# A change to a kernel

A Trainium2 kernel in Tile. Each change is traced through the code before it is run; then its result is given, and at the end why.

## The inputs

From the reference program:

~~~python
kernel_name = 'mk_adj_ffn_d1_adj_512_3b07e3'
def setup_inputs(seed: int = 0):
    np.random.seed(seed)
    _w = jnp.asarray
    def _rec_inputs():
        import jax
        import jax.numpy as jnp
        _gk = jax.random.key(seed)
        x = -0.0005207 + 1.001 * jax.random.normal(jax.random.fold_in(_gk, 1), (4096, 512), jnp.float32)
        _w = (1.0 + jnp.arange(4096, dtype=jnp.float32)) ** -0.5
        _w = _w / _w.mean()
        _pij = jnp.clip(0.00390625 * _w[:, None] * _w[None, :], 0.0, 1.0)
        _a = jax.random.uniform(jax.random.fold_in(_gk, 2), (4096, 4096)) < _pij
        _af = _a.astype(jnp.float32)
        adj = _af
        return x, adj
    x, adj = _rec_inputs()
    def _L0_gnn_setup():
        import jax, jax.numpy as jnp
        import numpy as np
        N = 4096
        INPUT_DIM = 512
        KEY_DIM = 64
        OUT_DIM = 512
        N_HEADS = 8
        IDENTITY_BIAS = 0.01
        MASK_VAL = 1e+16
        def _xavier(key, shape, gain=np.sqrt(2.0)):
            std = gain * np.sqrt(2.0 / (shape[-2] + shape[-1]))
            return jax.random.normal(key, shape, dtype=jnp.float32) * np.float32(std)
        key = jax.random.key(seed)
        kx, ka, kk, kq, kv, ko = jax.random.split(key, 6)
        node_matrix = jax.random.normal(kx, (N, INPUT_DIM), dtype=jnp.float32)
        adjacency_matrix = jax.random.bernoulli(ka, 0.01, (N, N)).astype(jnp.float32)
        Wks = _xavier(kk, (N_HEADS, INPUT_DIM, KEY_DIM))
        Wqs = _xavier(kq, (N_HEADS, INPUT_DIM, KEY_DIM))
        Wvs = _xavier(kv, (N_HEADS, INPUT_DIM, KEY_DIM))
        Wo = _xavier(ko, (N_HEADS, KEY_DIM, OUT_DIM))
        return {'node_matrix': node_matrix, 'adjacency_matrix': adjacency_matrix, 'Wks': Wks, 'Wqs': Wqs, 'Wvs': Wvs, 'Wo': Wo}
    _L0_gnn_all = _L0_gnn_setup()
    _L0_gnn_in = {k: v for k, v in _L0_gnn_all.items() if k in ('Wks', 'Wqs', 'Wvs', 'Wo', )}
    del _L0_gnn_all
    def _L0_ffn_setup():
        import jax, jax.numpy as jnp
        import numpy as np
        B, T, D = (4, 2048, 512)
        E, H, K = (8, 512, 2)
        key = jax.random.key(seed)
        ks = jax.random.split(key, 8)
        s_in = 1.0 / np.sqrt(D)
        s_h = 1.0 / np.sqrt(H)
        return {'x': jax.random.normal(ks[0], (B, T, D), dtype=jnp.float32), 'Wg': jax.random.uniform(ks[1], (D, E), jnp.float32, -s_in, s_in), 'bg': jax.random.uniform(ks[2], (E,), jnp.float32, -s_in, s_in), 'W1': jax.random.uniform(ks[3], (E, D, H), jnp.float32, -s_in, s_in), 'b1': jax.random.uniform(ks[4], (E, H), jnp.float32, -s_in, s_in), 'W2': jax.random.uniform(ks[5], (E, H, H), jnp.float32, -s_h, s_h), 'b2': jax.random.uniform(ks[6], (E, H), jnp.float32, -s_h, s_h)}
    _L0_ffn_all = _L0_ffn_setup()
    _L0_ffn_in = {k: v for k, v in _L0_ffn_all.items() if k in ('Wg', 'bg', 'W1', 'b1', 'W2', 'b2', )}
    del _L0_ffn_all
    return {
        "x": x,
        "adj": adj,
        "L0_gnn_Wks": _L0_gnn_in["Wks"],
        "L0_gnn_Wqs": _L0_gnn_in["Wqs"],
        "L0_gnn_Wvs": _L0_gnn_in["Wvs"],
        "L0_gnn_Wo": _L0_gnn_in["Wo"],
        "L0_ffn_Wg": _L0_ffn_in["Wg"],
        "L0_ffn_bg": _L0_ffn_in["bg"],
        "L0_ffn_W1": _L0_ffn_in["W1"],
        "L0_ffn_b1": _L0_ffn_in["b1"],
        "L0_ffn_W2": _L0_ffn_in["W2"],
        "L0_ffn_b2": _L0_ffn_in["b2"],
    }
~~~

## The kernel

This version passes the check below. Parts that the changes do not touch are left out, as marked.

~~~python
import math
from contextlib import ExitStack
import concourse.bass as bass
import concourse.tile as tile
from concourse import mybir
from concourse.bass import ts
from concourse.masks import make_identity
from concourse._compat import with_exitstack
F32 = mybir.dt.float32
BF16 = mybir.dt.bfloat16
I32 = mybir.dt.int32
I16 = mybir.dt.int16
# ... lines 13 to 15 left out
PSUM = bass.MemoryType.PSUM
DRAM = bass.MemoryType.DRAM
P = 128
EPS = 1e-5
IDENTITY_BIAS = 0.01
MASK_VAL = 1e16
LISTED = [
# ... lines 23 to 51 left out
):
    nc = tc.nc
    N, D = x.shape
    H, KD = Wo.shape[0], Wo.shape[1]
    E, _, HID = W1.shape
    DC = D // P
    HC = HID // P
    NT = N // P
    TB = 512
    NTB = N // TB
    TPB = TB // P
    NP = H * KD // P
    KV = 2 * H * KD
# ... lines 65 to 69 left out
    W = D + 4
    listed = [min(n, NT) for n in LISTED]
    QH = P // 2
    halves = [(min(a, n), min(b, n)) for a, b, n in zip(FIRST_ALONE, SECOND_FROM, listed)]
# ... lines 74 to 78 left out
    at = [sum(listed[:i]) for i in range(NT + 1)]
    const = ctx.enter_context(tc.tile_pool(name="const", bufs=1))
    dram = ctx.enter_context(tc.tile_pool(name="dram", bufs=1, space=DRAM))
    qT_d = dram.tile([P, NP, N], F32, name="qT_d")
    kT_d = dram.tile([P, NP, N], F32, name="kT_d")
# ... lines 84 to 87 left out
    ident = const.tile([P, P], F32, name="ident")
    make_identity(nc, ident)
# ... lines 90 to 99 left out
    key_of = const.tile([P, at[NT]], I32, name="key_of")
    mask_of = const.tile([P, at[NT]], I32, name="mask_of")
    longer = const.tile([P, 3, NT], F32, name="longer")
    fine = const.tile([P, NT, 2], F32, name="fine")
    wo = const.tile([P, NP, D], F32, name="wo")
# ... lines 105 to 109 left out
    nc.vector.tensor_copy(gather4, ident[:, :E])
    for r in range(1, 4):
        nc.vector.tensor_add(gather4, gather4, ident[:, r * Q4 : r * Q4 + E])
# ... lines 113 to 115 left out
    before = const.tile([P, E, E], F32, name="before")
# ... lines 117 to 122 left out
    ids = const.tile([P, NT], F32, name="ids")
    nc.gpsimd.iota(ids, pattern=[[P, NT]], base=0, channel_multiplier=1,
# ... lines 125 to 130 left out
    full = const.tile([P, NT], F32, name="full")
    nc.gpsimd.iota(full, pattern=[[P, NT]], base=0, channel_multiplier=0,
# ... lines 133 to 144 left out
    def inverse_root(mv):
# ... lines 146 to 150 left out
        for _ in range(3):
# ... lines 152 to 157 left out
    def transposed(psum, dst, src, name, tag="pt"):
        pt = psum.tile([P, DC, P], F32, tag=tag, name=f"pt_{name}")
        for c in range(DC):
            nc.tensor.transpose(pt[:, c, :], src[:, ts(c, P)], ident)
        nc.scalar.copy(dst, pt)
    AHEAD = 9
    items = [(i, c) for i in range(NT) for c in range(-1, listed[i])]
    q_in, kv, mask = {}, {}, {}
    packed = {}
    packed_d = dram.tile([NT * max(listed), P, P], F32, name="packed_d")
    packed_h = dram.tile([NT * max(listed), P, QH], F32, name="packed_h")
    waiting = []
    def load_q(i):
        q_in[i] = q_two[i % 2]
        for r in range(2):
            rows = slice(r * KD, (r + 1) * KD)
            nc.sync.dma_start(out=q_in[i][rows, :, r, :], in_=qT_d[rows, :, ts(i, P)])
# ... lines 175 to 179 left out
    def gather_mask(m, i, c):
        if half_of(i, c) is None:
            gather(m, adjT_rows, mask_of, i, c)
        else:
            gather(m[:, :QH], adjT_halves, mask_of, i, c)
    def packed_at(i, c):
        return (packed_d if half_of(i, c) is None else packed_h)[packed[i, c]]
    def mask_part(m, i, c):
        return m if half_of(i, c) is None else m[:, :QH]
    def fetch(n):
        i, c = items[n]
        kv[n] = kvp.tile([P, KV], F32, tag="kv", name=f"kv_{i}_{c}")
        mask[n] = kvp.tile([P, P], F32, tag="mask", name=f"mask_{i}_{c}")
        if c < 0:
            nc.sync.dma_start(out=kv[n], in_=kv_d[ts(i, P), :])
            nc.sync.dma_start(out=mask[n], in_=adjT[i, ts(i, P), :])
            return
        gather(kv[n], kv_d, key_of, i, c)
# ... lines 198 to 201 left out
        if waiting and n % 3 == 0:
            waiting.pop(0)[1]()
    C = N // P
    G = 4
# ... lines 206 to 209 left out
    with tc.tile_pool(name="wqkv", bufs=1) as wp, tc.tile_pool(name="p1", bufs=3) as work, tc.tile_pool(
        name="p1b", bufs=2
    ) as block, tc.tile_pool(name="lists", bufs=2) as lp, tc.tile_pool(
        name="ps1t", bufs=2, space=PSUM
    ) as ps_t, tc.tile_pool(name="ps1", bufs=3, space=PSUM) as ps, tc.tile_pool(
        name="ps1a", bufs=1, space=PSUM
    ) as ps_a, tc.tile_pool(
        name="ps1l", bufs=2, space=PSUM
    ) as ps_l, tc.manual_schedule():
        w = {n: wp.tile([P, DC, H * KD], F32, name=f"w{n}") for n in "kvq"}
        xts = {}
        def load_x1(i):
            xts[i] = work.tile([P, D], F32, tag="xt", bufs=6, name=f"xt_{i}")
            nc.sync.dma_start(out=xts[i], in_=x[ts(i, P), :])
        for i in range(TPB):
            load_x1(i)
        for n, src, queue in (("k", Wks, nc.scalar), ("v", Wvs, nc.scalar), ("q", Wqs, nc.sync)):
            for c in range(DC):
                queue.dma_start(out=w[n][:, c], in_=src[ts(c, P), :])
# ... lines 229 to 233 left out
        one_f = lp.tile([P, NT], F32, bufs=1, name="one_f")
# ... lines 235 to 247 left out
        other = lp.tile([P, NT], F32, bufs=1, name="other")
        part = lp.tile([P, NT], F32, bufs=1, name="part")
        nc.gpsimd.affine_select(
            out=other, in_=one_f, pattern=[[-P // NT, NT]], compare_op=ALU.is_ge,
            fill=0.0, base=0, channel_multiplier=1,
        )
        nc.gpsimd.affine_select(
            out=part, in_=one_f, pattern=[[P // NT, NT]], compare_op=ALU.is_gt,
            fill=0.0, base=P // NT, channel_multiplier=-1,
        )
        slots = lp.tile([P, max(listed) * P], I16, bufs=1, name="slots")
        nc.gpsimd.iota(slots, pattern=[[1, max(listed) * P]], base=0, channel_multiplier=0)
        slot_of = lp.tile([P, NT], F32, bufs=1, name="slot_of")
        nc.gpsimd.iota(slot_of, pattern=[[P, NT]], base=P, channel_multiplier=1,
                       allow_small_or_imprecise_dtypes=True)
        room = lp.tile([P, 3, NT], F32, bufs=1, name="room")
        for i in range(NT):
            for k, n in enumerate(halves[i] + (listed[i],)):
                nc.gpsimd.memset(room[:, k, i : i + 1], float(n * P))
        again_c = lp.tile([P, 3, G, C], F32, bufs=1, name="again_c")
        def list_constants():
            nc.vector.tensor_sub(step, ident, step)
# ... lines 270 to 276 left out
            for k in range(KV // D):
                nc.sync.dma_start(out=kv_d[N : N + 1, ts(k, D)], in_=blank[:1, :D])
# ... lines 279 to 282 left out
        def neighbours(i):
            g, j = divmod(i, G)
            if j == 0:
                flags[g] = lp.tile([P, 2, G, C], F32, tag="flags", name=f"flags_{g}")
            nc.vector.tensor_reduce(
                flags[g][:, :, j, :], adj_in.pop(i).rearrange("p c (h q) -> p h c q", h=2),
                axis=AX.X, op=ALU.max,
            )
        def count_1(g):
            f = flags.pop(g)
            parts = lp.tile([P, 3, G, C], F32, tag="parts", bufs=1, name=f"parts_{g}")
            nc.vector.tensor_mul(
                f, f,
                other[:, ts(g, G)].unsqueeze(1).unsqueeze(3).to_broadcast([P, 2, G, C]),
            )
            nc.vector.tensor_mul(parts[:, 1], f[:, 0], f[:, 1])
            nc.vector.tensor_sub(
                parts[:, 0::2], f, parts[:, 1].unsqueeze(1).to_broadcast([P, 2, G, C])
            )
            upto = lp.tile([P, 3, G, C], F32, tag="upto", bufs=1, name=f"upto_{g}")
            nc.vector.tensor_tensor_scan(
                upto.rearrange("p k j c -> p (k j c)"), again_c.rearrange("p k j c -> p (k j c)"),
                parts.rearrange("p k j c -> p (k j c)"), initial=0.0, op0=ALU.mult, op1=ALU.add,
            )
            x_g = lp.tile([P, 3, G, NX], BF16, tag="x", name=f"x_{g}")
            nc.vector.tensor_copy(x_g[:, :, :, :C], upto)
            row_x[g] = x_g
        def count_2(g):
            x_g = row_x[g]
            pb = ps_a.tile([P, 2, 3, G], F32, tag="a", name=f"pb_{g}")
            nc.tensor.matmul(
                pb[:, 0], below, x_g[:, :, :, C - 1], start=True, stop=False,
                skip_group_check=True,
            )
            for k in range(3):
                n = x_g[:, k, :, C - 1].unsqueeze(1)
                nc.tensor.matmul(
                    pb[:, 1, k:], ones, n.to_broadcast([P, 3 - k, G]), start=False,
                    stop=(k == 2), skip_group_check=True,
                )
                if k < 2:
                    nc.tensor.matmul(
                        pb[:, 0, k + 1 :], ones, n.to_broadcast([P, 2 - k, G]), start=False,
                        stop=(k == 1), skip_group_check=True,
                    )
            base[g] = pb
        def count_3(g):
            x_g, pb = row_x[g], base[g]
            b = lp.tile([P, 3, G], F32, tag="base", name=f"base_{g}")
            nc.vector.tensor_copy(b, pb[:, 0])
            nc.vector.tensor_tensor(
                longer[:, 0, ts(g, G)], pb[:, 1, 0], room[:, 0, ts(g, G)], op=ALU.is_lt
            )
            nc.vector.tensor_tensor(
                longer[:, 1:, ts(g, G)], pb[:, 1, 1:], room[:, 1:, ts(g, G)], op=ALU.is_gt
            )
            most = lp.tile([P, 3, G, NT], F32, tag="most", bufs=1, name=f"most_{g}")
            nc.vector.tensor_tensor(
                most, b.unsqueeze(3).to_broadcast([P, 3, G, NT]),
                full.unsqueeze(1).unsqueeze(1).to_broadcast([P, 3, G, NT]), op=ALU.is_ge,
            )
            hi = lp.tile([P, 3, G], F32, tag="hi", name=f"hi_{g}")
            nc.vector.tensor_reduce(hi, most, axis=AX.X, op=ALU.add)
            lo = lp.tile([P, 3, G], F32, tag="lo", name=f"lo_{g}")
# ... lines 347 to 349 left out
            nc.vector.tensor_copy(
                x_g[:, :, :, C + 2], number.unsqueeze(1).to_broadcast([P, 3, G])
            )
            past_b = lp.tile([P, 3, G], F32, tag="past_b", name=f"past_b_{g}")
            nc.vector.tensor_scalar(past_b, b, -1.0, 0.5, op0=ALU.mult, op1=ALU.add)
            base[g] = past_b
        def steps(g):
            x_g = row_x[g]
            pd = ps_a.tile([P, 3, G, NX], F32, tag="a", name=f"pd_{g}")
            nc.tensor.matmul(pd, step, x_g, start=True, stop=False, skip_group_check=True)
            nc.tensor.matmul(
                pd[:, 0], top, x_g[:, 2], start=False, stop=False, skip_group_check=True
            )
            nc.tensor.matmul(
                pd[:, 1:], corner, x_g[:, :2], start=False, stop=True, skip_group_check=True
            )
            pe = ps_l.tile([P, 2, G, NX], F32, tag="l", name=f"pe_{g}")
            nc.tensor.matmul(pe, around, x_g[:, 0::2], start=True, stop=True)
            dx = lp.tile([P, 5, G, NX], BF16, tag="dx", name=f"dx_{g}")
            nc.scalar.mul(dx[:, :3], pd, 0.5)
            nc.scalar.mul(dx[:, 3:], pe, 0.5)
            row_x[g] = dx
        def ranges(i):
            a, b = halves[i]
            return [(0, b), (a, b), (a, listed[i])]
        def begun(i):
            g, j = divmod(i, G)
            for k, (t0, t1) in enumerate(ranges(i)):
                if t0 == t1:
                    continue
                started[i, k] = lp.tile(
                    [P, (t1 - t0) * P], BF16, tag=f"started{k}_{i % 2}", bufs=1,
                    name=f"started_{i}_{k}",
                )
                nc.scalar.activation(
                    started[i, k], slots[:, t0 * P : t1 * P], AF.Sign,
                    bias=base[g][:, k, j : j + 1],
                )
        def chunks(i):
            return [(t0, min(CHUNK, listed[i] - t0)) for t0 in range(0, listed[i], CHUNK)]
        def list_rows(i, k):
            g, j = divmod(i, G)
            t0, m = chunks(i)[k]
            pr = ps_l.tile([P, CHUNK, NX], F32, tag="l", name=f"pr_{i}_{t0}")
            for t in range(m):
                h = half_of(i, t0 + t)
                of = [(0, 3)] if h == 0 else [(2, 4)] if h == 1 else [(0, 0), (1, 1), (2, 2)]
                for n, (q, r) in enumerate(of):
                    s = ts(t0 + t - ranges(i)[q][0], P)
# ... lines 399 to 403 left out
        def list_keys(i, k):
            t0, m = chunks(i)[k]
            pr = rows_of.pop((i, k))
            within = lp.tile([P, m], F32, tag="within", name=f"within_{i}_{t0}")
            nc.vector.scalar_tensor_tensor(
                within, pr[:, :m, C], -float(P), slot_of[:, t0 : t0 + m],
                op0=ALU.mult, op1=ALU.add,
            )
            nc.vector.tensor_sub(within, within, pr[:, :m, C + 1])
            past = lp.tile([P, m, C], F32, tag="past", name=f"past_{i}_{t0}")
            nc.vector.tensor_tensor(
                past, pr[:, :m, :C], within.unsqueeze(2).to_broadcast([P, m, C]),
                op=ALU.is_le,
            )
            key = lp.tile([P, m], F32, tag="key", name=f"key_{i}_{t0}")
            nc.vector.tensor_reduce(key, past, axis=AX.X, op=ALU.add)
            to = slice(at[i] + t0, at[i] + t0 + m)
            nc.vector.scalar_tensor_tensor(
                key, pr[:, :m, C + 2], float(C), key, op0=ALU.mult, op1=ALU.add
            )
            nc.vector.tensor_copy(key_of[:, to], key)
            a, b = halves[i]
            for h, u0, u1 in ((0, 0, a), (None, a, b), (1, b, listed[i])):
                u0, u1 = max(u0, t0), min(u1, t0 + m)
                if u0 < u1:
                    u = slice(at[i] + u0, at[i] + u1)
                    k = key[:, u0 - t0 : u1 - t0]
                    if h is None:
                        nc.gpsimd.tensor_scalar_add(mask_of[:, u], k, float(i * (N + 1)))
                    else:
                        nc.gpsimd.tensor_scalar(
                            mask_of[:, u], k, 2.0, float(2 * i * (N + 1) + h),
                            op0=ALU.mult, op1=ALU.add,
                        )
        mvs, xns, xTs = {}, {}, {}
        def tokens_1(i):
            b, t = divmod(i, TPB)
            if t == 0:
                mvs[b] = block.tile([P, TPB, 4], F32, tag="mv", name=f"mv_{b}")
            mean_var(work, mvs[b][:, t], xts[i], f"a{i}")
            if b == 0 and t == 0:
                inverse_root(mvs[b][:, :1])
            elif t == TPB - 1:
                inverse_root(mvs[b][:, int(b == 0) :])
        def tokens_2(i):
            b, t = divmod(i, TPB)
            xns[i] = work.tile([P, D], F32, tag="xn", name=f"xn_{i}")
            normalize(xns[i], xts.pop(i), mvs[b][:, t])
        def tokens_3(i):
            b, t = divmod(i, TPB)
# ... lines 454 to 493 stand in the diff
            for s, n in enumerate("kv"):
                pv = ps.tile([P, H * KD], F32, tag="mm", name=f"p{n}_{i}")
                for c in range(DC):
                    nc.tensor.matmul(
                        pv, xTs[b][:, c, ts(t, P)], w[n][:, c, :],
                        start=(c == 0), stop=(c == DC - 1),
                    )
                nc.scalar.copy(row[:, s], pv)
            nc.sync.dma_start(out=kv_d[ts(i, P), :], in_=row.rearrange("p s d -> p (s d)"))
        def project_q(b, p, qT):
            pq = ps.tile([P, TB], F32, tag="mm", name=f"pq_{b}_{p}")
            for c in range(DC):
                nc.tensor.matmul(
                    pq, w["q"][:, c, ts(p, P)], xTs[b][:, c, :],
                    start=(c == 0), stop=(c == DC - 1),
                )
            nc.scalar.mul(qT[:, p, :], pq, KD ** -0.5)
# ... lines 511 to 515 left out
        for t in range(1, TPB):
            tokens_2(t)
            tokens_3(t)
        for t in range(TPB):
            load_x1(TPB + t)
        list_constants()
        nc.sync.dma_start(out=out[N : N + P, :], in_=blank[:, :D])
        ready = []
        def pack():
            i, c = ready.pop(0)
            m = work.tile([P, P], F32, tag="mask", bufs=5, name=f"pm_{i}_{c}")
            gather_mask(m, i, c)
# ... lines 528 to 542 stand in the diff
                    if s < 4:
                        tokens_1(nxt + s)
                    else:
                        tokens_2(nxt + s - 4)
                        if b + 2 < NTB:
                            load_x1(nxt + TPB + s - 4)
                if s < 4:
                    project_kv(b, s)
                else:
                    if s == 4:
                        qT = block.tile([P, NP, TB], F32, tag="qT", name=f"qT_{b}")
                    project_q(b, s - 4, qT)
                    if s == 7:
# ... lines 556 to 564 stand in the diff
                    q_cm = tc.tile_pool(name="q", bufs=1, side="right")
                    qp = q_cm.__enter__()
                    q_two = [qp.tile([P, NP, 2, P], F32, name=f"q_{k}") for k in range(2)]
                    for t in q_two:
                        for r in range(2):
                            rows = slice(r * KD, (r + 1) * KD)
                            nc.gpsimd.memset(t[rows, :, 1 - r, :], 0.0)
                    load_q(0)
                    fetch(0)
            if u == 8 * NTB - 4:
                for n in range(1, AHEAD):
# ... lines 576 to 587 stand in the diff
    def gate_0(pt, row):
        for c in range(DC):
            nc.tensor.transpose(pt[:, c, :], row[:, ts(c, P)], ident)
    def gate_1(i, xT, psum, tag):
        pg = psum.tile([P, P], F32, tag=tag, name=f"pg_{i}")
        for c in range(DC):
            nc.tensor.matmul(
                pg[c * Q4 : (c + 1) * Q4], wg[:, c, :], xT[:, c, :], start=True, stop=True,
                tile_position=(0, c * Q4),
            )
        return pg
    def gate_2(i, pg, pool):
        l4 = pool.tile([P, P], F32, tag="l4", name=f"l4_{i}")
        nc.scalar.copy(l4, pg)
# ... lines 602 to 611 left out
        same = pool.tile([P, m, E, E], F32, tag="same", bufs=1, name=f"same_{name}")
        nc.vector.tensor_tensor(same, other, own, op=ALU.is_equal)
# ... lines 614 to 641 left out
    def route_3(m, l, rank, pp, rows, pool, name):
# ... lines 643 to 653 left out
        slot = pool.tile([P, m, 2], F32, tag="slot", name=f"slot_{name}")
        nc.vector.tensor_mul(is_k, is_k, place.unsqueeze(2).to_broadcast([P, m, 2, E]))
        nc.vector.tensor_reduce(slot, is_k, axis=AX.X, op=ALU.add)
# ... lines 657 to 660 left out
        nc.scalar.activation(less, less, AF.Exp)
# ... lines 662 to 664 left out
        nc.vector.tensor_mul(rows[:, :, D + 1], less, more)
        nc.vector.tensor_sub(rows[:, :, D + 2], more, rows[:, :, D + 1])
        nc.vector.tensor_copy(rows[:, :, D + 3], slot[:, :, 0])
        return slot_i
    scatters = []
    def route_4(rows, slot_i, j, k, at_once=False):
        s = nc.gpsimd.indirect_dma_start(
            out=xs_d, out_offset=bass.IndirectOffsetOnAxis(ap=slot_i[:, j, k : k + 1], axis=0),
            in_=rows[:, j, :], in_offset=None,
        )
        for t in scatters[: len(scatters) - at_once]:
            tc.declare_no_dep(s.ins, t.ins, reason="other rows")
        scatters.append(s)
    why = "computed from counts that sum to 2 N"
    def finish_routing(pool, psum, blank):
# ... lines 680 to 683 left out
        more = pool.tile([P, E, NT], F32, name="more")
        nc.vector.tensor_tensor(
            more, many.unsqueeze(2).to_broadcast([P, E, NT]),
            full.unsqueeze(1).to_broadcast([P, E, NT]), op=ALU.is_gt,
# ... lines 688 to 718 left out
        for e in range(E):
# ... lines 720 to 724 left out
            for t in scatters:
                tc.declare_no_dep(s.ins, t.ins, reason="other rows")
            scatters.append(s)
# ... lines 728 to 730 left out
    GROUPS = [4] * (NT // 4 - 1) + [2, 1, 1]
    with tc.tile_pool(name="p2a", bufs=2) as two, tc.tile_pool(
        name="p2o", bufs=1
    ) as single, tc.tile_pool(name="p3", bufs=2) as small, tc.tile_pool(
        name="ps_s", bufs=3, space=PSUM
    ) as ps_s, tc.tile_pool(name="ps_o", bufs=1, space=PSUM) as ps_o, tc.tile_pool(
        name="ps_k", bufs=1, space=PSUM
    ) as ps_k, tc.tile_pool(name="ps_e", bufs=2, space=PSUM) as ps_e:
# ... lines 739 to 742 left out
        ones32 = single.tile([P, Q4], F32, name="ones32")
        nc.vector.memset(ones32, 1.0)
        eye_d = single.tile([P, P], F32, name="eye_d")
        nc.vector.tensor_scalar_mul(eye_d, ident, DIAG)
        half_q = single.tile([P, 2, Q4], F32, name="half_q")
        nc.vector.memset(half_q, 0.0)
        spread = single.tile([P, NP, P], F32, name="spread")
# ... lines 750 to 752 left out
        for p in range(NP):
            u, j = divmod(p, 2)
            for r in range(2):
                row = (2 * u + r) * Q4 + j * Q4 // 2
                nc.vector.tensor_copy(
                    spread[:, p, r * KD : (r + 1) * KD],
                    ident[:, row : row + 1].to_broadcast([P, KD]),
                )
        x_in, kT, es, po, acc = {}, {}, {}, {}, {}
        group_of, groups = {}, []
        for m in GROUPS:
            i0 = sum(GROUPS[: len(groups)])
            groups.append((i0, m))
            for i in range(i0, i0 + m):
                group_of[i] = len(groups) - 1
        def load_x(i):
            x_in[i] = two.tile(
                [P, D], F32, tag="last" if i == NT - 1 else "xt", bufs=1, name=f"xr_{i}"
            )
# ... lines 772 to 781 stand in the diff
        def scores(n):
            i, c = items[n]
# ... lines 784 to 800 stand in the diff
            else:
                e = work.tile([P, H, P], F32, tag="e", name=f"e_{i}_{c}")
# ... lines 803 to 814 stand in the diff
            if c < 0:
                nc.vector.tensor_max(m, m, eye_d)
            m = mask_part(m, i, c)
            nc.vector.tensor_mul(e, e, m.unsqueeze(1).to_broadcast(e.shape))
        def values(n):
# ... lines 820 to 836 stand in the diff
                nc.vector.tensor_add(acc[i][:, :, q], acc[i][:, :, q], e)
        osb, sums, rinv, rb, py, mv, row, lg, x2T, l4 = ({} for _ in range(10))
        ranks, slots_i = {}, {}
# ... lines 840 to 851 stand in the diff
            j = i - i0
            if k == 1:
                sums[i] = ps_e.tile([P, P], F32, tag="e", name=f"sums_{i}")
                a = acc.pop(i)
                for t in range(2):
                    for q in range(4):
                        u, r = divmod(q, 2)
                        nc.tensor.matmul(
                            sums[i][q * Q4 : (q + 1) * Q4], half_q[:, t],
                            a[:, 2 * (2 * u + t) + r, :], start=(t == 0), stop=(t == 1),
                            tile_position=(0, q * Q4), skip_group_check=True,
                        )
            if k == 2:
                rinv[i] = single.tile([P, P], F32, tag="rinv", name=f"rinv_{i}")
                nc.vector.reciprocal(rinv[i], sums[i])
                test = single.tile([P, P], F32, tag="test", name=f"test_{i}")
                nc.scalar.activation(test, sums.pop(i), AF.Copy, accum_out=fine[:, i, 0:1])
            if k == 3:
                rb[i] = ps_e.tile([P, NP, P], F32, tag="e", name=f"rb_{i}")
                for p in range(NP):
                    nc.tensor.matmul(rb[i][:, p], spread[:, p], rinv[i], start=True, stop=True)
                test = single.tile([P, P], F32, tag="test", name=f"test2_{i}")
                nc.scalar.activation(test, rinv.pop(i), AF.Copy, accum_out=fine[:, i, 1:2])
            if k == 4:
                nc.vector.tensor_mul(osb[i], osb[i], rb.pop(i))
            if k == 5:
                py[i] = ps_e.tile([P, D], F32, tag="e", name=f"py_{i}")
                o = osb.pop(i)
                for p in range(NP):
                    nc.tensor.matmul(
                        py[i], o[:, p, :], wo[:, p, :], start=(p == 0), stop=(p == NP - 1)
                    )
            if k == 6:
                if j == 0:
                    while waiting and waiting[0][0] < g - 1:
                        waiting.pop(0)[1](True)
                    row[g] = small.tile(
                        [P, m, W], F32, tag=f"rows{m}", bufs=1 if m == 2 else 2, name=f"rows_{g}"
# ... lines 890 to 896 left out
                nc.vector.tensor_add(y, x_in[i], py.pop(i))
                nc.sync.dma_start(out=out[ts(i, P), :], in_=y)
# ... lines 899 to 901 left out
                if m > 1:
                    x_in.pop(i)
        def route(g):
            i0, m = groups[g]
            def norm(j):
                y = row[g][:, j, :D]
                normalize(y, y if m > 1 else x_in.pop(i0), mv[g][:, j])
# ... lines 909 to 911 left out
            def turn_x(j):
                pt = ps_e.tile([P, DC, P], F32, tag="e", name=f"pt_b{i0 + j}")
                gate_0(pt, row[g][:, j, :D])
                def then():
                    x2T[j] = single.tile([P, DC, P], F32, tag="x2T", name=f"x2T_{i0 + j}")
                    nc.scalar.copy(x2T[j], pt)
                return then
            def product(j):
                pg = gate_1(i0 + j, x2T.pop(j), ps_e, "e")
                def then():
                    l4[j] = gate_2(i0 + j, pg, single)
                return then
            def logits(j):
                pl = gate_3(i0 + j, l4.pop(j), ps_e, "e")
                def then():
                    nc.vector.tensor_add(lg[g][:, j], pl, bg_sb)
                    if j + 1 < m:
                        norm(j + 1)
                return then
            def rank():
                ranks[g] = route_1(m, lg[g], small, f"{g}")
            def place():
                r, chosen, counts = ranks.pop(g)
                pp = route_2(m, chosen, counts, ps_e, "e", f"{g}")
                def then():
                    slots_i[g] = route_3(m, lg.pop(g), r, pp, row[g], small, f"{g}")
                    for t in range(m):
                        for s in range(2):
                            waiting.append((g, lambda at_once=False, t=t, s=s: route_4(
                                row[g], slots_i[g], t, s, at_once)))
                return then
            todo = [start]
            for j in range(m):
                todo += [lambda j=j: turn_x(j), lambda j=j: product(j), lambda j=j: logits(j)]
            return todo + [rank, place]
        left = []
        def begin():
            while first_of_step:
                first_of_step.pop(0)()
        def later(n):
# ... lines 952 to 955 left out
            if jobs and not busy:
                then = jobs.pop(0)()
                if then:
                    first_of_step.append(then)
# ... lines 960 to 963 left out
            masked(n)
        loads = [(e, c) for e in range(E) for c in range(DC)]
        for n, (i, c) in enumerate(items):
            begin()
            if n + AHEAD < len(items):
                fetch(n + AHEAD)
            if c == 2 and i + 1 < NT:
                load_q(i + 1)
            if c == min(7, listed[i] - 1):
                load_x(i)
            if n >= 56 and n % 7 == 0 and loads:
# ... lines 975 to 981 stand in the diff
                scores(n + 2)
            values(n)
            later(n)
            if n + 2 < len(items):
# ... lines 986 to 992 stand in the diff
        w2_cm = tc.tile_pool(name="w2", bufs=1, side="right")
        w2p = w2_cm.__enter__()
        w2 = w2p.tile([P, E, HC, D], F32, name="w2")
        for e in range(E):
            nc.sync.dma_start(out=w2[:, e], in_=W2[e].rearrange("(c p) f -> p c f", p=P))
        order.__exit__(None, None, None)
        n = len(items)
        while n <= len(items) + LAST or jobs or first_of_step:
            begin()
            later(n)
            while waiting:
                waiting.pop(0)[1]()
            n += 1
        bad = small.tile([P, NT, 5], F32, name="bad")
# ... lines 1007 to 1017 left out
    with tc.tile_pool(name="end", bufs=1) as pool, tc.tile_pool(
# ... lines 1019 to 1024 left out
    with tc.If(again > 0):
        with tc.tile_pool(name="g0", bufs=1) as one, tc.tile_pool(
            name="g0t", bufs=1, space=PSUM
        ) as ps_t, tc.For_i(0, N, P) as t0:
            k = one.tile([P, D], F32, name="gkr")
            nc.sync.dma_start(out=k, in_=kv_d[bass.ds(t0, P), : H * KD])
            kt = one.tile([P, NP, P], F32, name="gkT")
            transposed(ps_t, kt, k, "gk")
            nc.sync.dma_start(out=kT_d[:, :, bass.ds(t0, P)], in_=kt)
        v_d = kv_d[:N, H * KD :].rearrange("(c p) d -> p c d", p=P)
        with tc.tile_pool(name="g1", bufs=1) as one, tc.tile_pool(
            name="g2", bufs=2
        ) as work, tc.tile_pool(name="gs", bufs=2, space=PSUM) as ps_s, tc.tile_pool(
            name="gt", bufs=2, space=PSUM
        ) as ps_t, tc.tile_pool(name="go", bufs=1, space=PSUM) as ps_o, tc.tile_pool(
            name="ge", bufs=1, space=PSUM
        ) as ps_e, tc.For_i(0, N, P) as t0:
            q = one.tile([P, NP, P], F32, name="gq")
# ... lines 1043 to 1045 left out
            po = ps_o.tile([P, H, KD], F32, name="gpo")
            rinv = one.tile([P, H], F32, name="grinv")
            for h in range(H):
                pr, r0 = divmod(h * KD, P)
# ... lines 1050 to 1052 left out
                nc.vector.tensor_max(d, d, ident)
                nc.vector.tensor_scalar(s, s, -1.0, MASK_VAL, op0=ALU.add, op1=ALU.mult)
                nc.vector.scalar_tensor_tensor(
                    d, ident, IDENTITY_BIAS, d, op0=ALU.mult, op1=ALU.add
                )
                top = None
                for j in range(N // TB):
                    k = work.tile([P, TB], F32, tag="gk", name=f"gk_{h}_{j}")
                    nc.sync.dma_start(out=k, in_=kT_d[:, pr, ts(j, TB)])
                    pss = ps_s.tile([P, TB], F32, tag="s", name=f"gps_{h}_{j}")
                    nc.tensor.matmul(
                        pss, q[r0 : r0 + KD, pr, :], k[r0 : r0 + KD, :],
                        start=True, stop=True,
                    )
                    new = work.tile([P, 1], F32, tag=f"top{j}", name=f"gtop_{h}_{j}")
                    nc.vector.tensor_tensor_reduce(
                        out=s[:, ts(j, TB)], in0=pss, in1=s[:, ts(j, TB)], scale=1.0,
                        scalar=-3.0e38 if top is None else top,
# ... lines 1071 to 1076 left out
                nc.scalar.activation(s, s, AF.Exp, bias=neg, accum_out=total)
                nc.vector.reciprocal(rinv[:, h : h + 1], total)
                for g in range(NT // TPB):
                    vh = work.tile([P, TPB, KD], F32, tag="gv", name=f"gv_{h}_{g}")
                    nc.sync.dma_start(out=vh, in_=v_d[:, ts(g, TPB), ts(h, KD)])
                    pt = ps_t.tile([P, TPB, P], F32, tag="t", name=f"gpt_{h}_{g}")
                    for j in range(TPB):
                        nc.tensor.transpose(pt[:, j, :], s[:, ts(g * TPB + j, P)], ident)
                    sT = work.tile([P, TPB, P], F32, tag="sT", name=f"gsT_{h}_{g}")
                    nc.vector.tensor_copy(sT, pt)
                    for j in range(TPB):
                        m = g * TPB + j
                        nc.tensor.matmul(
                            po[:, h, :], sT[:, j, :], vh[:, j, :],
                            start=(m == 0), stop=(m == NT - 1),
                        )
            o = one.tile([P, H, KD], F32, name="go")
            nc.vector.tensor_mul(o, po, rinv.unsqueeze(2).to_broadcast([P, H, KD]))
            oT = one.tile([P, NP, P], F32, name="goT")
            transposed(ps_e, oT, o.rearrange("p h k -> p (h k)"), "go")
            py = ps_e.tile([P, D], F32, tag="y", name="gpy")
            for c in range(NP):
                nc.tensor.matmul(
                    py, oT[:, c, :], wo[:, c, :], start=(c == 0), stop=(c == NP - 1)
# ... lines 1101 to 1105 left out
        with tc.tile_pool(name="g3", bufs=1) as one, tc.tile_pool(
            name="g3p", bufs=1, space=PSUM
        ) as psum:
            now = one.tile([P, 1], F32, name="gnow")
            nc.vector.tensor_copy(now, number)
            with tc.For_i(0, N, P) as t0:
                xt = one.tile([P, D], F32, name="gx2")
                nc.sync.dma_start(out=xt, in_=out[bass.ds(t0, P), :])
                rows = one.tile([P, 1, W], F32, name="grows")
                nc.vector.tensor_copy(rows[:, :, D].bitcast(I32), now)
                nc.vector.tensor_scalar_add(now, now, float(P))
# ... lines 1117 to 1119 left out
                normalize(rows[:, 0, :D], xt, m[:, 0])
                xT = one.tile([P, DC, P], F32, name="gx2T")
                transposed(psum, xT, rows[:, 0, :D], "g", "a")
# ... lines 1123 to 1127 left out
                slot_i = route_3(1, l, rank, pp, rows, one, "g")
                for k in range(2):
                    scatters.clear()
                    route_4(rows, slot_i, 0, k)
            scatters.clear()
        with tc.tile_pool(name="g4", bufs=1) as pool, tc.tile_pool(
# ... lines 1134 to 1136 left out
    with tc.tile_pool(name="p4", bufs=2) as work, tc.tile_pool(
        name="ps_x", bufs=2, space=PSUM
    ) as ps_x, tc.tile_pool(name="ps_h", bufs=2, space=PSUM) as ps_h, tc.tile_pool(
        name="ps_t", bufs=2, space=PSUM
    ) as ps_t, tc.tile_pool(name="ps_y", bufs=2, space=PSUM) as ps_y:
        rows, es, xTs, bs, hs, hTs = {}, {}, {}, {}, {}, {}
        def fetch(b):
# ... lines 1144 to 1156 left out
            rows[b], es[b], bs[b] = r, e, bb
        def turn(b):
            xT = work.tile([P, DC, P], F32, tag="xT", name=f"xT4_{b}")
            transposed(ps_x, xT, rows[b], f"e{b}")
# ... lines 1161 to 1172 left out
        def turn_hidden(b):
            pt = ps_t.tile([P, HC, P], F32, tag="t", name=f"pht_{b}")
            for c in range(HC):
                nc.tensor.transpose(pt[:, c, :], hs[b][:, ts(c, P)], ident)
# ... lines 1177 to 1179 left out
        def second(b):
            r = rows[b]
# ... lines 1182 to 1227 left out
def kernel(**inputs):
# ... lines 1229 to 1240 left out
    for name in _INS:
        a = _np.ascontiguousarray(inputs[name])
        arrays[f"in_{name}_dram"] = a
        args.append(
            nc.dram_tensor(
# ... lines 1246 to 1248 left out
    for i, (shape, dtype) in enumerate(_OUTS):
        dt = _mybir.dt.from_np(_np.dtype(dtype))
        args.append(nc.dram_tensor(f"out_{i}_dram", shape, dt, kind="ExternalOutput").ap())
# ... lines 1252 to 1255 left out
~~~

## The check

Each version is built for the chip and then run in the instruction-level simulator with its race detector on. The run must end, and the outputs must be finite and agree with the reference within bounds. A version can fail by a data race, a semaphore race, a deadlock, NaN or inf, wrong values, a read of memory that it has not written, or a refusal by the build. The simulator fills memory that was never written with NaN and refuses most reads of bytes that still belong to an earlier tile. Tile gives a tile its slot at its first write; tiles of one tag take their slots in the order in which the code first writes them, while other ready work may be reordered; a deadlock over slots is found when the kernel is built.

## Change 1, to the kernel above

~~~diff
--- before.py
+++ after.py
@@ -454,40 +454,30 @@
             if t == 0:
                 xTs[b] = block.tile([P, DC, TB], F32, tag="xT", name=f"xT_{b}")
             transposed(ps_t, xTs[b][:, :, ts(t, P)], xns.pop(i), f"a{i}")
-        def lists_at(g, s):
+        def lists_of(g):
             def rows(i):
                 for k in range(len(chunks(i))):
                     list_rows(i, k)
-                    if k:
-                        list_keys(i, k - 1)
+                    if k + 1 < len(chunks(i)):
+                        list_keys(i, k)
             def keys(i):
                 list_keys(i, len(chunks(i)) - 1)
             i = g * G
-            if s == 0:
-                count_1(g)
-                return [lambda: count_2(g)]
-            if s == 1:
+            def counted():
                 count_3(g)
                 begun(i)
-                return [lambda: steps(g)]
-            if s == 2:
-                begun(i + 1)
-                return []
-            if s == 3:
-                return [lambda: rows(i)]
-            if s == 4:
-                keys(i)
-                begun(i + 2)
-                return [lambda: rows(i + 1)]
-            if s == 5:
-                keys(i + 1)
-                begun(i + 3)
-                return [lambda: rows(i + 2)]
-            if s == 6:
-                keys(i + 2)
-                return [lambda: rows(i + 3)]
-            keys(i + 3)
-            return []
+            yield lambda: count_1(g), None
+            yield None, lambda: count_2(g)
+            yield counted, None
+            yield lambda: begun(i + 1), lambda: steps(g)
+            yield None, None
+            for j in range(G):
+                yield None, lambda: rows(i + j)
+                def then():
+                    keys(i + j)
+                    if j + 2 < G:
+                        begun(i + j + 2)
+                yield then, None
         def project_kv(b, t):
             i = b * TPB + t
             row = work.tile([P, 2, H * KD], F32, tag="kv", name=f"kv_{i}")
@@ -528,15 +518,33 @@
             packed[i, c] = len(packed)
             nc.sync.dma_start(out=packed_at(i, c), in_=mask_part(m, i, c))
         load_at = {13 * i // 8: i for i in range(NT)}
-        lists_from = {13 * (g * G + G - 1) // 8 + 3: g for g in range(NTB)}
+        lists_from = {13 * (g * G + G - 1) // 8 + 4: g for g in range(NTB)}
+        lists = []
         for u in range(8 * NTB + 1):
             b, s = divmod(u, 8)
             if u in load_at:
                 load_adj(load_at[u])
             due = []
-            for k in range(8):
-                if u - k in lists_from:
-                    due += lists_at(lists_from[u - k], k)
+            if u in lists_from:
+                lists.append((lists_from[u], lists_of(lists_from[u])))
+            for _ in range(1 if u < 8 * NTB - 10 else 2):
+                for g, todo in list(lists):
+                    now = next(todo, None)
+                    if now is None:
+                        lists.remove((g, todo))
+                        ready += [
+                            (i, c) for i in range(g * G, g * G + G) for c in range(listed[i])
+                            if c % 5 in (1, 3)
+                        ]
+                        continue
+                    if now[0]:
+                        now[0]()
+                    if now[1]:
+                        due.append(now[1])
+                if u >= 8 * NTB - 10:
+                    for f in due:
+                        f()
+                    due = []
             nxt = (b + 1) * TPB
             if b < NTB:
                 if b + 1 < NTB:
@@ -556,9 +564,9 @@
                         nc.sync.dma_start(out=qT_d[:, :, ts(b, TB)], in_=qT)
                 if b + 1 < NTB and s >= 4:
                     tokens_3(nxt + s - 4)
-            if u - 2 in load_at:
-                neighbours(load_at[u - 2])
-                if load_at[u - 2] == NT - 1:
+            if u - 3 in load_at:
+                neighbours(load_at[u - 3])
+                if load_at[u - 3] == NT - 1:
                     ap_cm.__exit__(None, None, None)
                     kv_cm = tc.tile_pool(name="kv", bufs=AHEAD + 1, side="right")
                     kvp = kv_cm.__enter__()
@@ -576,12 +584,6 @@
                     fetch(n)
             for f in due:
                 f()
-            if u - 8 in lists_from:
-                g = lists_from[u - 8]
-                ready += [
-                    (i, c) for i in range(g * G, g * G + G) for c in range(listed[i])
-                    if c % 5 in (1, 3)
-                ]
             if u < 8 * NTB - 4:
                 for _ in range(min(3, len(ready))):
                     pack()
@@ -772,10 +774,17 @@
             nc.sync.dma_start(out=x_in[i], in_=x[ts(i, P), :])
         def turn(n):
             kT[n] = work.tile([P, NP, P], F32, tag="kT", bufs=3, name=f"kT_{n}")
-            pk = ps_k.tile([P, NP, P], F32, tag="k", name=f"pk_{n}")
+            pk = ps_k.tile([P, 2, TB], F32, tag="k", name=f"pk_{n}")
             for p in range(NP):
-                nc.tensor.transpose(pk[:, p, :], kv[n][:, ts(p, P)], ident)
-            nc.scalar.copy(kT[n], pk)
+                for r in range(2):
+                    half = slice(r * KD, (r + 1) * KD)
+                    nc.tensor.transpose(
+                        pk[:, r, ts(p, KD)], kv[n][half, ts(p, P)], ident[half, half]
+                    )
+            nc.scalar.copy(
+                kT[n].rearrange("k p (r j) -> k r p j", r=2),
+                pk[:, :, : NP * KD].rearrange("k r (p j) -> k r p j", p=NP),
+            )
         def queries(i, c):
             h = half_of(i, c)
             return slice(0, P) if h is None else ts(h, QH)
@@ -784,17 +793,6 @@
             full = half_of(i, c) is None
             q = queries(i, c)
             k = kT.pop(n)
-            s = []
-            for p in range(NP):
-                if p == 0 or full and p == NP // 2:
-                    s.append(ps_s.tile(
-                        [P, NP // 2, 2, P] if full else [P, NP, 2, QH], F32, tag="s",
-                        name=f"s{p}_{i}_{c}",
-                    ))
-                nc.tensor.matmul(
-                    s[-1][:, p - (len(s) - 1) * NP // 2], k[:, p, :], q_in[i][:, p, :, q],
-                    start=True, stop=True,
-                )
             if c < 0:
                 e = two.tile([P, H, P], F32, tag="acc", name=f"acc_{i}")
                 acc[i] = e
@@ -803,12 +801,29 @@
                 if not full:
                     e = e.rearrange("p h q -> p (h q)")[:, : H * QH]
                     e = e.rearrange("p (h q) -> p h q", h=H)
-            m = H // len(s)
-            for j, t in enumerate(s):
-                nc.scalar.activation(
-                    e[:, j * m : (j + 1) * m], t.rearrange("p a r q -> p (a r) q"), AF.Exp
-                )
             es[n] = e
+            if full:
+                s = [
+                    ps_s.tile([P, NP, P], F32, tag="s", name=f"s{r}_{i}_{c}") for r in range(2)
+                ]
+                for p in range(NP):
+                    for r in range(2):
+                        rows = slice(r * KD, (r + 1) * KD)
+                        nc.tensor.matmul(
+                            s[r][:, p, :], k[rows, p, :], q_in[i][rows, p, r, :],
+                            start=True, stop=True,
+                        )
+                for r in range(2):
+                    nc.scalar.activation(
+                        e.rearrange("p (a r) q -> p r a q", r=2)[:, r], s[r], AF.Exp
+                    )
+            else:
+                s = ps_s.tile([P, NP, 2, QH], F32, tag="s", name=f"s_{i}_{c}")
+                for p in range(NP):
+                    nc.tensor.matmul(
+                        s[:, p], k[:, p, :], q_in[i][:, p, :, q], start=True, stop=True
+                    )
+                nc.scalar.activation(e, s.rearrange("p a r q -> p (a r) q"), AF.Exp)
         def masked(n):
             i, c = items[n]
             e, m = es[n], mask.pop(n)
@@ -820,17 +835,14 @@
             i, c = items[n]
             e = es.pop(n)
             if c < 0:
-                po[i] = [
-                    ps_o.tile([P, NP // 2, 2, P], F32, tag=f"o{j}", name=f"po{j}_{i}")
-                    for j in range(2)
-                ]
+                po[i] = ps_o.tile([P, NP, P], F32, tag="o", name=f"po_{i}")
             v = kv.pop(n)[:, H * KD :]
             q = queries(i, c)
-            for p in range(NP):
-                j, t = divmod(p, NP // 2)
+            for h in range(H):
+                p, r = divmod(h, 2)
                 nc.tensor.matmul(
-                    po[i][j][:, t, :, q], v[:, ts(p, P)], e[:, 2 * p : 2 * p + 2, :],
-                    start=(c < 0 and t == 0), stop=(c == listed[i] - 1),
+                    po[i][r * KD : (r + 1) * KD, p, q], v[:, ts(h, KD)], e[:, h, :],
+                    start=(c < 0 and p == 0), stop=(c == listed[i] - 1),
                     skip_group_check=True,
                 )
             if c >= 0:
@@ -840,12 +852,6 @@
         LAST = 6
         jobs = []
         first_of_step = []
-        def take(i):
-            osb[i] = single.tile([P, NP, P], F32, tag="o", name=f"o_{i}")
-            for j, t in enumerate(po.pop(i)):
-                for r in range(2):
-                    rows = slice(r * KD, (r + 1) * KD)
-                    nc.scalar.copy(osb[i][rows, ts(j, NP // 2), :], t[rows, :, r, :])
         def piece(i, k):
             g = group_of[i]
             i0, m = groups[g]
@@ -975,7 +981,8 @@
                 e, d = loads.pop(0)
                 nc.sync.dma_start(out=w1[:, e, d], in_=W1[e, ts(d, P), :])
             if c < 0 and i:
-                take(i - 1)
+                osb[i - 1] = single.tile([P, NP, P], F32, tag="o", name=f"o_{i - 1}")
+                nc.scalar.copy(osb[i - 1], po.pop(i - 1))
             if n + 3 < len(items):
                 turn(n + 3)
             if n + 2 < len(items):
@@ -986,7 +993,8 @@
                 masked(n + 2)
             if c == listed[i] - 1:
                 left.append((n, i))
-        take(NT - 1)
+        osb[NT - 1] = single.tile([P, NP, P], F32, tag="o", name=f"o_{NT - 1}")
+        nc.scalar.copy(osb[NT - 1], po.pop(NT - 1))
         work_cm.__exit__(None, None, None)
         q_cm.__exit__(None, None, None)
         kv_cm.__exit__(None, None, None)
~~~

### Trace

1. Hunks in order.
 - `lists_at(g, s)`, eight fixed phases, becomes the generator `lists_of(g)`. It touches `started{k}_{i % 2}`, PSUM tags "a" and "l", `row_x`, `base`.
 - Inside `rows`, `list_keys(i, k)` directly follows `list_rows(i, k)`.
 - `lists_from` moves from +3 to +4. A `lists` driver advances each live generator once per `u`, or twice from `u = 8 * NTB - 10`. `ready` is filled when a generator ends.
 - `neighbours` runs at `u - 3` instead of `u - 2`.
 - `turn`: `pk` becomes `[P, 2, TB]`, with half-height transposes and a rearranged copy into `kT`.
 - `scores`: the full case uses 64-row matmuls into `s[0]` and `s[1]`, tag "s".
 - `values`: `po[i]` is one `[P, NP, P]` tile, with per-head matmuls into partition halves.
 - `take` is replaced by one whole copy, at two places.

2. Generator binding. `yield lambda: count_1(g), None` is a pair, because the comma ends the lambda. `lambda: rows(i + j)` captures `j` late, but it sits in `due` and runs before the next `next(todo)`, so `j` is still current. `(None, None)` is not `None`, so the idle step does not end the generator. This closes.

3. Timetable. Let u0 be a group's start.
 - u0 is `count_1`; +1 is `count_2` (due); +2 is `count_3` with `begun(i)`; +3 is `begun(i+1)` with `steps` (due); +4 is idle.
 - +5 is `rows(i)`; +6 is `keys(i)`, `begun(i+2)`; +7 is `rows(i+1)`; +8 is `keys(i+1)`, `begun(i+3)`.
 - +9 is `rows(i+2)`; +10 is `keys(i+2)`; +11 is `rows(i+3)`; +12 is `keys(i+3)`; +13 ends.
 Starts are `13 * (4g + 3) // 8 + 4`: 8, 15, 21, 28, 34, 41, 47, 54. The spacing is 6 or 7 while a group lasts 13, so two groups overlap. In the old code a group's last `rows` was at phase 6 and the next group's first `begun` was at u0+7 or later, so the `started` lifetimes did not cross.

4. Do the `started` lifetimes cross now? The tile has `tag=f"started{k}_{i % 2}", bufs=1`. Group 0 starts at 8 and group 1 at 15.
 - `begun(3)` runs at u=16 and its reader `rows(3)` is due at u=19.
 - `begun(5)`, also parity 1, runs at u=15+3=18.
 - `begun(4)` runs at u=17, ahead of `rows(2)`, which is due at the end of u=17.
 So a new tile of a one-slot tag is first written, in code order, before the old tile's last readers. Tile must hold the activation of `begun(5)` until the matmuls of `rows(3)` finish. The lists of `halves` are left out, but a nonempty list uses range 0 or range 2, and row blocks 3 and 5 need share only one nonempty range `k`.

5. Can the late reader still run while ScalarE is held? The region is under `tc.manual_schedule()`, so printed order is taken as each engine's order. ACT queues are strict FIFO, as the Trainium skill states in its PSUM page.
 - At u=17, `begun(4)` waits for `rows(2)`. PE first passes `project_kv(2, 1)`, two tiles of tag "mm" with `bufs=3`, whose u=16 predecessors were already copied. Then `rows(2)` runs. This first crossing can clear if the wait is only between engines.
 - ACT then makes the u=17 copies and reaches `begun(5)` at u=18, waiting for `rows(3)`.
 - PE at u=18 (b=2, s=2) runs `project_kv(2, 2)`: two "mm" tiles. Their `nc.scalar.copy(row[:, s], pv)` stand behind `begun(5)`, because the list block is printed before `if b < NTB:`.
 - PE at u=19 runs `project_kv(2, 3)`: its k tile takes the third "mm" slot, and its v tile needs one of the u=18 slots.
 - That slot is freed by a ScalarE copy behind `begun(5)`. `begun(5)` waits for `rows(3)`, run by `for f in due` after `project_kv(2, 3)` on PE.
 The cycle is: ACT `begun(5)` → PE `rows(3)` → PE `project_kv(2, 3)` v tile → ACT copy after `begun(5)`. Nothing printed breaks it.

6. Does a middle trip differ? Group 1 starts at 15 and group 2 at 21. `begun(9)` is at 24 and `rows(7)` at 26. Between them PE must pass `project_kv` at 24, 25 and 26: six "mm" tiles over three slots, with ACT held. The same cycle is wider here. In the tail (u≥54), `project_kv` is still present for b=7 until u=59, and group 7's `begun(29)` in u=55 precedes `rows(27)` in u=56. The crossing repeats.

7. Other list tiles. Tag "a" (`bufs=1`): `pb` is consumed by `count_3`, and `pd` is copied by ACT in `steps`; the groups' uses alternate without crossing. Tag "l" has two slots; one held `pr` leaves a slot for `pe`. `dx` with two slots: group g is read until +11, g+1 is written at +9 or +10, g+2 after +12. These close.

8. `neighbours` at `u - 3`: loads at u=0, 1, 3 leave three adjacency tiles alive at u=3 before `neighbours(0)`. The pool's `bufs` is in left-out lines, so this stays undecided. `count_1` at +4 follows the last `neighbours` at +3, so `flags` is written first.

9. `turn`: `pk` is 2 × 512 × 4 = 4 KiB, two banks. `r=0` and `r=1` are different row tiles and write different banks, as the tensor and PSUM pages require. The copy reads the first 256 columns of each bank, which the four 64-column transposes write. Banks: "s" 3, "o" 1, "k" 2, "e" 2, total 8. It fits.

10. `scores`: rows 0–63 go to `s[0]`, rows 64–127 to `s[1]`, separate banks, each 2 KiB. Head 2p+r goes to `e.rearrange("p (a r) q -> p r a q", r=2)[:, r]`, matching a=p. The nonzero part of `q_in[rows, :, r, :]` is what `load_q` writes. It closes.

11. `values`: heads with p=0 have `start` and clear quadrants 0–1 (r=0) and 2–3 (r=1) separately. Later p write onto cleared bits and overwrite. Column tiles may share a bank. The whole copy gives osb the layout that `take` produced. It closes.

12. Weighing. The attention hunks hold up. The list pipeline now lets group g+1 claim one-slot `started` tiles before group g has read them, and step 5 gives a closed cycle through the three "mm" slots at u=18–19. It arises at slot scheduling, before any value is computed. The remaining doubt is how freely `manual_schedule` may move PE work. The forecast is a deadlock found at the build.

Verdict before the run: it deadlocks (chance of passing: 18 in 100).

### Result

The version deadlocked.

~~~text
DeadlockException: Deadlock detected!
Tile started_5_0_1040 (needed by I-1041, InstActivation from kernel.py::384) is waiting for a slot of tag 'started0_1' of pool 'lists' (bufs=1); all of that tag's slots are held by started_3_0_910.
Tile pv_11_1096 (needed by I-1097, InstMatmult from kernel.py::487) is waiting for a slot of tag 'mm' of pool 'ps1' (bufs=3); all of that tag's slots are held by pk_10_1050, pk_11_1090, pv_10_1056.
If the tiles on a line above must be live at the same time, raise bufs= for their tag or give some of them another tag.
  line 1260, in kernel: with _tile.TileContext(nc) as tc:
~~~

## Trying a fix

Step 5 found it: `started_5_0_1040` waits on `started_3_0_910`, while `pv_11_1096` finds tag `mm` full. The repair can delay a group's first `begun` calls past the previous group's `rows` of equal parity, without adding space.

~~~diff
--- before.py
+++ after.py
@@ -464,16 +464,15 @@
                 list_keys(i, len(chunks(i)) - 1)
             i = g * G
-            def counted():
-                count_3(g)
-                begun(i)
             yield lambda: count_1(g), None
             yield None, lambda: count_2(g)
-            yield counted, None
-            yield lambda: begun(i + 1), lambda: steps(g)
-            yield None, None
+            yield lambda: count_3(g), None
+            yield None, lambda: steps(g)
+            yield lambda: begun(i), None
             for j in range(G):
                 yield None, lambda: rows(i + j)
                 def then():
                     keys(i + j)
+                    if j == 0:
+                        begun(i + 1)
                     if j + 2 < G:
                         begun(i + j + 2)
~~~

`begun(i)` moves to +4 and `begun(i + 1)` to +6. With starts 6 or 7 apart these are at least +10 and +12 of the previous group, after its `rows` at +9 and +11; each still precedes its own `rows`. The doubled tail keeps an offset of 7. No tile or slot is added. The adjacency pool's left-out depth and the attention hunks, which the build had not yet proved, are the remaining risk. Chance of passing: 82 in 100.

The patched version passed the check.

The run confirms that the later `begun` calls clear the deadlock and that the whole change builds and simulates cleanly; the patched version was not run on a chip. The patch cures the fault: groups still overlap, and each activation still precedes its own `rows`. It gives up the idle step and the earlier start of two `begun` calls per group. No run tested the attention hunks alone. No second place needs mending.

## Why change 1 failed

With `bufs=1`, the first write of the next tile waits for the last read of the one before. Under a fixed order this wait is harmless when that read is printed first. When it is printed later, the order still clears if the read needs nothing behind the held write on its engine, and deadlocks if it does. Here the tag is `tag=f"started{k}_{i % 2}"`, so tiles of one range and one parity share a slot, also across groups.

Before the change, a group's last `rows` was printed before the next group's first `begun`, which kept these lines safe. Spreading a group over 13 steps, while groups start 6 or 7 apart, removed that protection; the wait it left on ScalarE then closed through the "mm" copies behind it.

On a chip. The build stops while the instructions are being ordered, so no program exists and nothing reaches a chip.

The trace in hindsight. The forecast was right. Steps 4 and 5 decided it, and both hold. Step 6's "The crossing repeats" holds, but in the tail `rows(27)` runs in the first pass of u=56, ahead of that step's `project_kv`, so only `project_q`'s single "mm" tile lies between; a second deadlock there is not run. Step 4 lacked the values of `halves`; the message's `started0_1` settles that range 0 is shared. The matmuls in `list_rows` that read `started` stand in left-out lines; the printed slice `s` and the slot still held by `started_3_0_910` fit them. Step 12's open point, whether `manual_schedule` may move PE work, is answered as far as this case needs: the message fits the printed order that step 5 assumed. Step 8 rested on a left-out `bufs`; the patched version keeps `neighbours` at `u - 3` and passes, so that doubt closes.

To carry over. When a change stretches a staged pipeline under a manual schedule so that successive groups overlap, compare each one-slot tag's last read in one group with the next group's first write, then follow what the stalled engine's later copies would have freed.
